# A change to a kernel

A Trainium2 kernel in raw Bass. Each change is traced through the code before it is run; then its result is given, and at the end why.

## The inputs

From the reference program:

~~~python
kernel_name = 'mk_vit_tower_cls_d1_tok_img768_r4_edfae6'
~~~

The reference program's inputs, by name, type and shape:

~~~text
x: float32 [16, 96, 96, 3]
cls_tok: float32 [1, 1, 192]
L0_tok_W: float32 [768, 192]
L0_tok_b: float32 [192]
L0_tok_pos_emb: float32 [36, 192]
L0_attn_w_attn: float32 [192, 576]
L0_attn_b_attn: float32 [576]
L0_attn_w_proj: float32 [192, 192]
L0_attn_b_proj: float32 [192]
L0_attn_w_mem: float32 [192, 384]
L0_attn_b_mem: float32 [384]
L0_attn_w_alpha: float32 [384, 192]
L0_attn_b_alpha: float32 [192]
L0_attn_memory_features: float32 [1, 100, 192]
L0_ffn_v_w: float32 [192]
L0_ffn_v_b: float32 []
L0_ffn_gate_w: float32 [192, 8]
L0_ffn_gate_b: float32 [8]
L0_ffn_w1: float32 [8, 192, 768]
L0_ffn_b1: float32 [8, 768]
L0_ffn_w2: float32 [8, 768, 192]
L0_ffn_b2: float32 [8, 192]
L0_ffn_out_w: float32 [2, 192]
L0_ffn_out_b: float32 [192]
L0_ffn_bk_scale: float32 [192]
~~~

## The kernel

This version passes the check below. Parts that the changes do not touch are left out, as marked.

~~~python
from contextlib import ExitStack
import concourse.bass as bass
from concourse import mybir
ALU = mybir.AluOpType
ACT = mybir.ActivationFunctionType
F32 = mybir.dt.float32
U32 = mybir.dt.uint32
I32 = mybir.dt.int32
BF16 = mybir.dt.bfloat16
AX_X = mybir.AxisListType.X
# ... lines 11 to 17 stand in the diff
    CK = patches.shape[0]
# ... lines 19 to 25 stand in the diff
    ROWS = [min(P, N - P * t) for t in range(T)]
    NB = (2 * N - E) // P + E
    DS = D + 2
    NW = 3
    FM = F // P
    U = B // 2
    with ExitStack() as ctx:
        def sb(name, shape, dt=F32):
            return ctx.enter_context(nc.sbuf_tensor(name, shape, dt))
        def sem(name):
            return ctx.enter_context(nc.semaphore(name))
        ps = ctx.enter_context(nc.psum_tensor("ps", [P, 8, 512], F32))
        psf = ps[:, :, :].rearrange("p a b -> p (a b)")
        at = 0
# ... lines 40 to 43 left out
        cst = sb("cst", [P, at])
        def const(name, rows=P):
            return cst[0:rows, named[name][0]:named[name][1]]
# ... lines 47 to 53 stand in the diff
        xn = sb("xn", [P, T, D])
        st6 = sb("st6", [P, T, 6])
        mv = sb("mv", [P, T, 2])
        eps = sb("eps", [P, T])
        half = sb("half", [P, T])
        rstd = sb("rstd", [P, T])
        xT = sb("xT", [P, 2, N])
        XR = B * 2 * S
        xrf = sb("xr", [P, 2 * XR + P])
        xr = xrf[:, 0:2 * XR].rearrange("p (m b r s) -> p m b r s", m=2, b=B, r=2)
# ... lines 64 to 69 left out
        wm = weights(2, 2 * D)
# ... lines 71 to 76 left out
        mid = sb("mid", [P, 2 * HH * N])
        kd = mid[:, :].rearrange("p (m j n) -> p m j n", m=2, j=HH)
        xg = mid[:, 0:NB * DS].rearrange("p (b n) -> p b n", b=NB)
        mf = sb("mf", [M, D])
        mT = sb("mT", [P, 2, M])
        mkd = sb("mkd", [P, 2, HH, M])
        mvz = sb("mvz", [P, NH, 32])
        NE_ = 4
        Eb = sb("Eb", [P, NE_, 512])
# ... lines 86 to 88 left out
        NPT = 3
        PTs = sb("PTs", [P, NPT, 512])
        vbd = sb("vbd", [P, 2, 2, D])
        aT = sb("aT", [P, 2, N])
        a1T = sb("a1T", [P, 2, N])
        th = sb("th", [H, 2, 2, P])
        df = sb("df", [H, 2, 2, P])
        fT = sb("fT", [P, 2, N])
        lg = sb("lg", [P, T, E])
        m8 = sb("m8", [P, T, 8])
        i8 = sb("i8", [P, T, 8], U32)
# ... lines 100 to 104 left out
        ohs = sb("ohs", [P, T, E], BF16)
        trib = sb("trib", [P, P], BF16)
        oneb = sb("oneb", [P, P], BF16)
# ... lines 108 to 114 left out
        ebi = sb("ebi", [1, NB], I32)
# ... lines 116 to 123 left out
        zero = sb("zero", [P, DS])
        comb = sb("comb", [P, 2, T, E])
        vrow = sb("vrow", [1, N])
        vrev = sb("vrev", [1, N])
# ... lines 128 to 133 left out
        one32 = sb("one32", [2 * B, 1])
# ... lines 135 to 139 left out
        ft = sb("ft", [B, 2, S])
        R = E + 3
        feats = sb("feats", [R, N])
# ... lines 143 to 161 stand in the diff
        s_mem = sem("memory_landed")
        s_wat = sem("attn_weights_landed")
        s_wal = sem("alpha_weights_landed")
        s_ow = sem("spec_weights_landed")
        s_set = sem("pool_setup")
        s_wz = sem("weight_rows_cleared")
        s_w1z = sem("expert_weight_rows_cleared")
        s_mt = sem("memory_transposed")
        s_mtc = sem("memory_transposed_copied")
        s_mkv = sem("memory_kv_ready")
        s_mkc = sem("memory_keys_spread")
        s_mvc = sem("memory_values_spread")
        s_xr_a = sem("tokens_repeated_by_act")
        s_xr_v = sem("tokens_repeated_by_dve")
        s_tok = sem("tokens_summed")
        s_h = sem("tokens_copied")
# ... lines 178 to 180 left out
        s_rstd = sem("rstd_ready")
        s_xn = sem("tokens_normalised")
        s_xt = sem("tokens_transposed")
        s_xtc_a = sem("tokens_copied_by_act")
        s_xtc_v = sem("tokens_copied_by_dve")
# ... lines 186 to 216 left out
        s_fe = sem("features_landed")
        s_owb = sem("spec_weights_scaled")
        s_lgz = sem("route_steps")
        s_eb = sem("block_experts_ready")
        s_sl = sem("slots_ready")
        s_cb = sem("shares_ready")
        s_ct = sem("shares_transposed")
        s_ctc = sem("shares_copied")
# ... lines 225 to 231 stand in the diff
        s_bt = sem("block_transposed")
        s_btc = sem("block_transposed_copied")
        s_h1 = sem("hidden_summed")
# ... lines 235 to 251 stand in the diff
        for u in range(U):
            UNITS.append(("self", u, 0))
            UNITS += [("mem", *divmod(j, 3)) for j in range(2 * u, min(2 * u + 2, 3 * T))]
# ... lines 255 to 257 left out
        for kind, _, _ in UNITS:
# ... lines 259 to 261 left out
        assert sum(1 for kind, _, _ in UNITS if kind == "mem") == 3 * T
# ... lines 263 to 267 left out
        LAST_UNIT = [max(i for i in range(NU) if UNITS[i][:1] + UNITS[i][1:2] == ("mem", t)
                         or i in SELF and 2 * S * UNITS[i][1] < P * t + ROWS[t]) for t in range(T)]
# ... lines 270 to 291 left out
        PAIRS = [-(-(P * t + ROWS[t]) // (2 * S)) for t in range(T)]
        def last_probs(i):
            return act_use["probs", i, 1 if UNITS[i][0] == "self" else 0]
        GROUPS = ((range(0, 3), slice(0, 3 * P)), (range(3, T), slice(3 * P, N)))
        assert 3 * P >= N2
        QK_BANK = ((4, 5, 6, 7), (1, 3, 0, 2))
        def group_bank(g, m):
            return ps[0:H, g + 2 * m, 0:GROUPS[g][1].stop - GROUPS[g][1].start]
        def token_half(a):
            return slice(a * N2, (a + 1) * N2)
        def repeated(m, a):
            b = slice(a * B // 2, (a + 1) * B // 2)
            return xr[:, m, b, :, :], xT[:, m, :].rearrange("p (b s) -> p b s", b=B)[:, b, None, :].broadcast_to([P, B // 2, 2, S])
        def unit_shape(i):
            kind, a, _ = UNITS[i]
            return (P, NH, S) if kind == "self" else (ROWS[a], 4, M)
# ... lines 308 to 314 stand in the diff
            m = ROWS[t]
            n = slice(P * t, P * t + m)
            eng.wait_ge(s_oc["self"], PAIRS[t])
            eng.wait_ge(s_oc["mem"], t + 1)
            eng.tensor_tensor(df[:, t % 2, :, 0:m], aT[0:H, :, n], a1T[0:H, :, n], ALU.subtract).then_inc(s_df, 1)
            eng.tensor_tensor(fT[0:H, :, n], aT[0:H, :, n], a1T[0:H, :, n], ALU.add).then_inc(s_df, 1)
        def blend(eng, t):
            m = ROWS[t]
            n = slice(P * t, P * t + m)
            eng.wait_ge(s_abr, act_use["blend", t] + 1)
            eng.wait_ge(s_df, 2 * t + 2)
            eng.tensor_tensor(df[:, t % 2, :, 0:m], th[:, t % 2, :, 0:m], df[:, t % 2, :, 0:m], ALU.mult).then_inc(s_fu, 1)
            eng.wait_ge(s_fu, t + 1)
# ... lines 328 to 337 stand in the diff
            sp.dma_start(mf[:, :], memory).then_inc(s_mem, 16)
            sp.dma_start(wsb[0:H, 0:first], weights_in[:, 0:first]).then_inc(s_wat, 16)
            sp.wait_ge(s_wz, 1)
            sp.dma_start(wsb[H:H + 1, 0:first], biases_in[:, 0:first]).then_inc(s_wat, 16)
            sp.dma_start(wsb[0:H, first:], weights_in[:, first:]).then_inc(s_wal, 16)
            sp.dma_start(wsb[H:H + 1, first:], biases_in[:, first:]).then_inc(s_wal, 16)
            sp.dma_start(ow[0:E, :], b2).then_inc(s_ow, 16)
            sp.dma_start(ow[E:E + 2, :], out_w).then_inc(s_ow, 16)
# ... lines 346 to 364 stand in the diff
                    sp.wait_ge(s_xg[b % 4], 16 * (b // 4))
                sp.dma_start(xg[:, b, :], xs_dram[bass.DynSlice(r, 1)].rearrange("b p n -> p (b n)")).then_inc(s_xg[b % 4], 16)
            for t in range(T):
                sp.wait_ge(s_dbr, dve_use["proj", t] + 1)
                sp.dma_start(sums[1 + P * t:1 + P * t + ROWS[t], :], h[0:ROWS[t], t, :]).then_inc(s_res, 16)
            sp.wait_ge(s_eb, 1)
            sp.wait_ge(s_w1z, 1)
            load_w1(0)
            sp.wait_ge(s_brow, 1)
# ... lines 374 to 397 stand in the diff
                pool.memset(dst, value).then_inc(s_set, 1)
# ... lines 399 to 417 stand in the diff
                pool.tensor_tensor(rstd[:, t0:t1], mv[:, t0:t1, 1], eps[:, t0:t1], ALU.add).then_inc(s_ve, 1)
                pool.wait_ge(s_ve, n + 1)
# ... lines 420 to 440 stand in the diff
                e = unit_tile(Eb[:, i % NE_, :], i)
                pool.tensor_tensor(e, e, rs[0:m, i % NE_, 0:nh, None].broadcast_to([m, nh, w]), ALU.mult).then_inc(s_pr, 1)
            def scatter(t, k):
                if t == 0:
                    pool.wait_ge(s_zs, 16)
                    pool.wait_ge(s_id, 1)
                pool.wait_ge(s_sl, t + 1)
                pool.wait_ge(s_xk, t + 1)
                pool.indirect_dma_start(out=xs_rows, out_offset=bass.IndirectOffsetOnAxis(ap=sli[0:ROWS[t], t, k:k + 1], axis=0),
                                        in_=xk[0:ROWS[t], k, t, :], in_offset=None).then_inc(s_sct, 16)
            for i in range(STEPS):
                for t in range(T):
                    if i == PROJ[t] + 1:
                        rstd_of(t, t + 1, len(GROUPS) + t)
# ... lines 455 to 463 left out
                        if i == RANK[t] + 1 + k:
                            scatter(t, k)
# ... lines 466 to 509 stand in the diff
                for j in range(HH):
                    act.activation(kd[:, 0, j, n], ps[:, QK_BANK[a][0], 0:N2], ACT.Copy, scale=headmask[:, j:j + 1]).then_inc(s_kc_a, 1)
                for m in range(2):
                    act.wait_ge(s_q, 2 * a + m + 1)
# ... lines 514 to 524 stand in the diff
                act.activation(e, e, ACT.Exp).then_inc(s_exp, 1)
            def copy_probs(i):
                kind, a, g = UNITS[i]
                for r in range(2 if kind == "self" else 1):
# ... lines 529 to 534 left out
                    if kind == "self":
                        act.activation(PTs[:, k % NPT, 0:3 * P], bank[:, 0:3 * P], ACT.Copy).then_inc(s_abr, 1)
                    else:
                        m = ROWS[a]
                        act.activation(PTs[:, k % NPT, :].rearrange("p (c m) -> p c m", c=4)[:, :, 0:m],
                                       bank.rearrange("p (c m) -> p c m", c=4)[:, :, 0:m], ACT.Copy).then_inc(s_abr, 1)
            def halves_bank(u, m):
                return ps[0:H, ACT_BANK[u % 3], 0:2 * P].rearrange("p (a m) -> p a m", a=2)[:, :, 0:m]
            def copy_heads(i):
                kind, a, g = UNITS[i]
                o = ps[0:H, O_BANK, O_COL[kind]:O_COL[kind] + 256].rearrange("p (a m) -> p a m", a=2)
                if kind == "self":
                    w = 2 * S
                    act.wait_ge(s_o, i + 1)
                    act.activation(aT[0:H, :, w * a:w * a + w], o[:, :, 0:w], ACT.Copy).then_inc(s_oc[kind], 1)
                elif g == 2:
                    m = ROWS[a]
                    act.wait_ge(s_o, i + 1)
                    act.activation(a1T[0:H, :, P * a:P * a + m], o[:, :, 0:m], ACT.Copy).then_inc(s_oc[kind], 1)
            def tanh(t):
# ... lines 555 to 558 left out
                act.activation(th[:, t % 2, :, 0:ROWS[t]], halves_bank(u, ROWS[t]), ACT.Tanh, scale=0.5).then_inc(s_abr, 1)
            def copy_tokens(t):
# ... lines 561 to 563 left out
                act.activation(xT[0:H, :, P * t:P * t + m], halves_bank(u, m), ACT.Copy).then_inc(s_abr, 1)
# ... lines 565 to 584 left out
            for b in range(NB):
                act.wait_ge(s_bt, b + 1)
                act.wait_ge(s_set, filled("XT"))
                act.activation(XT[0:H, b % 2, :, :], ps[0:H, 6 + b % 2, 0:256].rearrange("p (a m) -> p a m", a=2), ACT.Copy).then_inc(s_btc, 1)
                for n in range(2):
                    if n == 0 and b >= 2:
                        act.wait_ge(s_y, b - 1)
                    act.wait_ge(s_h1, 2 * b + n + 1)
                    act.activation(hT[:, b % 2, 3 * n:3 * n + 3, :], ps[:, 2 * (b % 2) + n, 0:3 * P].rearrange("p (f m) -> p f m", f=3),
# ... lines 594 to 599 stand in the diff
                step[s] += 1
                ins.then_inc(s, 1)
                dve.wait_ge(s, step[s])
            def moments(n, t):
                m = ROWS[t]
                dve.bn_stats(st6[0:m, t, :], h[0:m, t, :]).then_inc(s_st, 1)
                dve.wait_ge(s_st, T * n + t + 1)
                dve.bn_aggr(mv[0:m, t, :], st6[0:m, t, :]).then_inc(s_ag, 1)
            def normalise_group(g):
                dve.wait_ge(s_rstd, g + 1)
                for t in GROUPS[g][0]:
                    m = ROWS[t]
                    dve.tensor_scalar(xn[0:m, t, :], h[0:m, t, :], mv[0:m, t, 0:1], rstd[0:m, t:t + 1], ALU.subtract, ALU.mult).then_inc(s_xn, 1)
            dve.wait_ge(s_set, filled("mv"))
# ... lines 614 to 621 stand in the diff
                dve.tensor_copy(xT[0:H, 0, n], group_bank(g, 0)).then_inc(s_xtc_v, 1)
            dve.wait_ge(s_set, filled("xT"))
# ... lines 624 to 629 stand in the diff
                dve.tensor_copy(*repeated(1, a)).then_inc(s_xr_v, 1)
# ... lines 631 to 642 stand in the diff
                dve.wait_ge(s_dbf, u + 1)
                dve.tensor_reduce(mx[0:m, i % NE_, 0:nh], unit_tile(ps[:, DVE_BANK[u % 3], :], i), AX_X, ALU.max).then_inc(s_mx, 1)
            def shift(i):
# ... lines 646 to 650 left out
                dve.tensor_tensor(unit_tile(Eb[:, i % NE_, :], i), unit_tile(ps[:, DVE_BANK[u % 3], :], i),
                                  mx[0:m, i % NE_, 0:nh, None].broadcast_to([m, nh, w]), ALU.subtract).then_inc(s_dbr, 1)
            def sums(i):
                m, nh, w = unit_shape(i)
                dve.wait_ge(s_exp, i + 1)
                dve.tensor_reduce(sm[0:m, i % NE_, 0:nh], unit_tile(Eb[:, i % NE_, :], i), AX_X, ALU.add).then_inc(s_sum, 1)
# ... lines 657 to 660 left out
            def mask_values(i):
# ... lines 662 to 665 left out
                dve.tensor_tensor(vbd[:, u % 2, :, :], ps[:, V_BANK, 0:2 * D].rearrange("p (a n) -> p a n", a=2),
                                  vmask[:, None, :].broadcast_to([P, 2, D]), ALU.mult).then_inc(s_vc, 1)
            def project(t):
# ... lines 669 to 671 left out
                dve.scalar_tensor_tensor(out=h[0:m, t, :], in0=ps[0:m, DVE_BANK[u % 3], 0:D], scalar=0.5, in1=h[0:m, t, :],
                                         op0=ALU.mult, op1=ALU.add).then_inc(s_dbr, 1)
                dve.wait_ge(s_dbr, u + 1)
                moments(1, t)
            def normalise(t):
                m = ROWS[t]
                dve.wait_ge(s_rstd, len(GROUPS) + t + 1)
                dve.tensor_scalar(xk[0:m, 0, t, 0:D], h[0:m, t, :], mv[0:m, t, 0:1], rstd[0:m, t:t + 1], ALU.subtract, ALU.mult).then_inc(s_xn, 1)
            def choose(t):
# ... lines 681 to 683 left out
                dve.tensor_copy(lg[0:m, t, :], ps[0:m, DVE_BANK[u % 3], 0:E]).then_inc(s_dbr, 1)
# ... lines 685 to 687 left out
                dve.tensor_tensor(g1[:, t:t + 1], m8[:, t, 1:2], m8[:, t, 0:1], ALU.subtract).then_inc(s_g1, 1)
# ... lines 689 to 691 left out
                dve.tensor_tensor(ohs[:, t, :], oh[:, 0, t, :], oh[:, 1, t, :], ALU.add).then_inc(s_oh, 1)
# ... lines 693 to 696 left out
                ins = dve.tensor_tensor(rb[:, :], rank[:, 0:E], const("region"), ALU.add)
# ... lines 698 to 709 left out
            dve.tensor_copy(trib[:, :], const("before"))
            dve.wait_ge(s_set, len(FILLS))
# ... lines 712 to 740 left out
            route(dve.tensor_tensor(cmp8[:, :, :], nblk[:, None, :].broadcast_to([P, E, E]), const("through").rearrange("p (a e) -> p a e", a=E), ALU.mult))
# ... lines 742 to 744 left out
            dve.tensor_scalar(ebi[:, :], ebf[:, :], float(E - 1), None, ALU.min).then_inc(s_eb, 1)
            route(dve.tensor_tensor(gapb[:, :, :], cmpb[:, :, :], gap[:, None, :].broadcast_to([1, NB, E]), ALU.mult))
            route(dve.tensor_reduce(row_f[:, :], gapb[:, :, :], AX_X, ALU.add))
            route(dve.tensor_tensor(row_f[:, :], row_f[:, :], const("block", 1), ALU.add))
            dve.tensor_scalar(row_i[:, :], row_f[:, :], float(T * E), None, ALU.min).then_inc(s_brow, 1)
# ... lines 750 to 753 left out
            for k in range(2):
                route(dve.tensor_tensor(comb[:, k, :, :], oh[:, k, :, :], xk[:, k, :, D + 1:D + 2].broadcast_to([P, T, E]), ALU.mult))
            dve.tensor_tensor(comb[:, 0, :, :], comb[:, 0, :, :], comb[:, 1, :, :], ALU.add).then_inc(s_cb, 1)
            def copy_block(b):
                if b % 4 == 0:
                    n = slice(b, min(b + 4, NB))
                    for r in range(b, min(b + 4, NB)):
                        dve.wait_ge(s_xg[r % 4], 16 * (r // 4 + 1))
                    dve.tensor_scalar(slot_dummy[:, n], xg[:, n, D], 0.0, const("dummy"), ALU.is_equal, ALU.mult).then_inc(s_row, 1)
                    dve.wait_ge(s_row, b // 2 + 1)
# ... lines 764 to 771 stand in the diff
            dve.tensor_copy(feats[0:E, :], psf[0:E, 4 * 512:4 * 512 + N]).then_inc(s_ctc, 1)
            dve.wait_ge(s_ar, 32)
            link(dve.tensor_scalar(ar[:, :], ar[:, :], -2.0, None, ALU.add))
            link(dve.tensor_tensor(asg[:, :], ar[:, :], const("alternate", 2 * B), ALU.mult))
            dve.tensor_copy(dre[:, 0, 1:2], one32[:, :])
            link(dve.tensor_copy(dre[:, 0, 0:1], asg[:, 0:1]))
            for n in range(1, S):
# ... lines 779 to 781 left out
                link(dve.tensor_reduce(dn[:, :], dsq[:, :], AX_X, ALU.add))
                link(dve.reciprocal(dri[:, :], dn[:, :]))
                dve.tensor_scalar(dre[:, n, 0:1], dre[:, n - 1, 0:1], dri[:, 0:1], asg[:, n:n + 1], ALU.mult, ALU.add)
                link(dve.tensor_scalar(dre[:, n, 1:2], dre[:, n - 1, 1:2], dri[:, 0:1], 1.0, ALU.mult, ALU.add))
            dve.tensor_tensor(dre[:, :, 0], dre[:, :, 0], const("alternate", 2 * B), ALU.mult).then_inc(s_sn, 1)
            dve.wait_ge(s_bwd, 16)
            rev = bw[:, ::-1, :]
            link(dve.tensor_tensor(z[:, :, :], dre[0:B, :, :], rev, ALU.add))
            link(dve.tensor_tensor(z[:, :, 0], z[:, :, 0], ar[0:B, :], ALU.subtract))
            link(dve.tensor_scalar(z[:, :, 1], z[:, :, 1], -1.0, None, ALU.add))
            link(dve.tensor_tensor(zz[:, :, :], z[:, :, :], z[:, :, :], ALU.mult))
            link(dve.tensor_reduce(zn[:, :], zz[:, :, :], AX_X, ALU.add))
            link(dve.reciprocal(zr[:, :], zn[:, :]))
            link(dve.tensor_tensor(ft[:, :, :], z[:, :, :].rearrange("p s c -> p c s"), zr[:, None, :].broadcast_to([B, 2, S]), ALU.mult))
            dve.tensor_scalar(ft[:, :, :], ft[:, :, :], -10.0, 10.0, ALU.max, ALU.min).then_inc(s_z, 1)
# ... lines 797 to 814 stand in the diff
                pe.matmul(ps[0:m, 3 + t, 0:D], sel[:, P * t:P * t + m], sel[:, N:N + D], start=True, stop=False)
            for c in range(CK):
                pe.wait_ge(s_x[c], 16)
                for t in range(T):
                    m = ROWS[t]
# ... lines 820 to 836 stand in the diff
                    pe.wait_ge(s_xn, t + 1)
# ... lines 838 to 859 stand in the diff
            pe.wait_ge(s_qc, 4)
            pe.wait_ge(s_kc_a, 2 * HH)
            pe.wait_ge(s_kc_v, 2 * HH)
# ... lines 863 to 872 left out
            def scores(i):
# ... lines 874 to 881 left out
                else:
                    rows = ROWS[a]
# ... lines 884 to 950 left out
            def project_tile(t):
# ... lines 952 to 956 left out
                pe.matmul(o, fT[:, 1, n], wp[:, 1, :], start=False, stop=True).then_inc(s_dbf, 1)
            def turn(t):
# ... lines 959 to 962 left out
                pe.transpose(o[0:H, P:P + m], xk[0:m, 0, t, H:D], ident[0:m, 0:m]).then_inc(s_abf, 1)
            def gate(t):
# ... lines 965 to 969 left out
                pe.matmul(o, xT[:, 1, n], gv[:, 1, :], start=False, stop=True).then_inc(s_dbf, 1)
# ... lines 971 to 1017 left out
            def spread(b):
                pe.wait_ge(s_xg[b % 4], 16 * (b // 4 + 1))
                if b >= 2:
                    pe.wait_ge(s_btc, b - 1)
                for m in range(2):
                    ins = pe.transpose(ps[0:H, 6 + b % 2, P * m:P * m + P], xg[:, b, H * m:H * m + H], ident)
                ins.then_inc(s_bt, 1)
            def hidden(b):
                w = b % NW
                pe.wait_ge(s_w1[w], 32 * (b // NW + 1))
                pe.wait_ge(s_btc, b + 1)
                if b >= 2:
                    pe.wait_ge(s_ge, 2 * b - 2)
                for f in range(FM):
                    o = ps[:, 2 * (b % 2) + f // 3, P * (f % 3):P * (f % 3) + P]
                    pe.matmul(o, W1[:, w, 0, P * f:P * f + P], XT[:, b % 2, 0, :], start=True, stop=False)
                    ins = pe.matmul(o, W1[:, w, 1, P * f:P * f + P], XT[:, b % 2, 1, :], start=False, stop=True)
# ... lines 1035 to 1050 stand in the diff
                    spread(b + 1)
                hidden(b)
                if b == 0:
                    turn_shares()
                if b == 1:
# ... lines 1056 to 1072 stand in the diff
    from concourse import mybir as _mybir
    from concourse.bass_utils import run_bass_kernel_spmd as _run
    nc = _bacc.Bacc("TRN2", target_bir_lowering=False, num_devices=1)
    arrays, args = {}, []
    given = {name: _np.asarray(a, dtype=_np.float32) for name, a in inputs.items()}
    def give(name, a):
        a = _np.ascontiguousarray(a)
        arrays[f"in_{name}"] = a
        args.append(nc.dram_tensor(f"in_{name}", a.shape, _mybir.dt.from_np(a.dtype), kind="ExternalInput").ap())
    tokens, width = 16 * 37, 192
    x = given["x"].reshape(16, 6, 16, 6, 16, 3).transpose(2, 4, 5, 0, 1, 3).reshape(768, 16, 36)
    x = _np.concatenate([_np.zeros((768, 16, 1), _np.float32), x], axis=2).reshape(6, 128, tokens)
    give("patches", _np.concatenate([x, given["L0_tok_W"].reshape(6, 128, width)], axis=2))
    s = _np.arange(tokens)[None, :] % 37
    row = _np.arange(38)[:, None]
    where = _np.where(row < 36, s == row + 1, _np.where(row == 36, s == 0, s > 0)).astype(_np.float32)
    rows = _np.concatenate([given["L0_tok_pos_emb"], given["cls_tok"][0], given["L0_tok_b"][None, :]], axis=0)
    give("places", _np.concatenate([where, rows], axis=1))
    def halves(name, n):
        w = given[name].reshape(-1, 96, n)
        return w.transpose(1, 0, 2).reshape(96, -1)
    def last_half(name, halves_, n):
        return _np.concatenate([_np.zeros((1, (halves_ - 1) * n), _np.float32), given[name].reshape(1, n)], axis=1)
    give("weights", _np.concatenate([halves("L0_attn_w_mem", 384), halves("L0_attn_w_attn", 576), halves("L0_attn_w_alpha", 192),
                                     halves("L0_attn_w_proj", 192), halves("L0_ffn_gate_w", 8), halves("L0_ffn_v_w", 1)], axis=1))
    give("biases", _np.concatenate([last_half("L0_attn_b_mem", 2, 384), last_half("L0_attn_b_attn", 2, 576),
# ... lines 1099 to 1105 stand in the diff
    tables = {
        "ident": p == _np.arange(128),
        "headmask": p // 16 == _np.arange(6),
        "vmask": p // 37 == (_np.arange(192) // 16) % 2,
        "iota": e + 0 * p,
        "blocks_from": 128 * _np.arange(5) + 0 * p,
        "through": (e[None, :] <= e[:, None]).reshape(1, 64) + 0 * p,
        "block": _np.arange(17) + 0 * p,
        "no_token": 100 * (128 * _np.arange(5) + p >= 592),
        "before": p < _np.arange(128),
# ... lines 1116 to 1121 stand in the diff
    give("consts", consts)
    args.append(nc.dram_tensor("out_0", (16, 37, 192), _mybir.dt.float32, kind="ExternalOutput").ap())
    vit_block(nc, *args)
    r = _run(nc, [arrays], core_ids=[0])
    return r.results[0]["out_0"]
~~~

## The check

Each version is built for the chip and then run in the instruction-level simulator with its race detector on. The run must end, and the outputs must be finite and agree with the reference within bounds. A version can fail by a data race, a semaphore race, a deadlock, NaN or inf, wrong values, a read of memory that it has not written, or a refusal by the build. The simulator fills memory that was never written with NaN and refuses most reads of bytes that still belong to an earlier tile.

## Change 1, to the kernel above

~~~diff
--- before.py
+++ after.py
@@ -11,7 +11,7 @@
 P = 128
 CONSTS = (("ident", 128), ("headmask", 6), ("vmask", 192), ("iota", 8), ("blocks_from", 5), ("through", 64),
           ("block", 17), ("no_token", 5), ("before", 128), ("alternate", 37),
-          ("region", 8), ("token", 5), ("dummy", 1))
+          ("region", 8), ("token", 5), ("dummy", 1), ("column", 128))
 def vit_block(nc, patches, places, weights_in, biases_in, memory, w1, b1, w2, b2, out_w, out_b, bk_scale, consts, out):
     B, S, D = out.shape
     N = B * S
@@ -19,7 +19,7 @@
     N2 = N // 2
     NH, DH = 12, 16
     M = memory.shape[0]
-    E, _, F = w1.shape
+    E, F = b1.shape
     H = D // 2
     HH = NH // 2
     T = -(-N // P)
@@ -47,7 +47,7 @@
         ident = const("ident")
         headmask = const("headmask")
         vmask = const("vmask")
-        early = sb("early", [P, NW * 2 * F + NW * FM * D])
+        early = sb("early", [P, NW * 2 * F + E * FM * D])
         pT = sb("pT", [P, CK, N + D])
         sel = sb("sel", [S + 1, N + D])
         h = sb("h", [P, T, D])
@@ -143,19 +143,24 @@
         ow = sb("ow", [R, D])
         bk = sb("bk", [R, D])
         W1 = early[:, 0:NW * 2 * F].rearrange("p (w a f) -> p w a f", w=NW, a=2)
-        W2 = early[:, NW * 2 * F:NW * 2 * F + NW * FM * D].rearrange("p (w m n) -> p w m n", w=NW, m=FM)
+        W2 = early[:, NW * 2 * F:].rearrange("p (e m n) -> p e m n", e=E, m=FM)
         XT = sb("XT", [P, 2, 2, P])
-        hT = sb("hT", [P, 2, FM, P])
-        ysb = sb("ysb", [P, 3, D])
-        acc = sb("acc", [P, T, D])
+        spare = mid[:, NB * DS:]
+        hT = spare[:, 0:2 * FM * P].rearrange("p (k f m) -> p k f m", k=2, f=FM)
+        ysb = spare[:, 2 * FM * P:2 * FM * P + 3 * D].rearrange("p (k n) -> p k n", k=3)
+        acc = spare[:, 2 * FM * P + 3 * D:2 * FM * P + (3 + T) * D].rearrange("p (t n) -> p t n", t=T)
         xk = pT[:, :, :].rearrange("p c n -> p (c n)")[:, 0:2 * T * DS].rearrange("p (k t n) -> p k t n", k=2, t=T)
+        pick = pT[:, :, :].rearrange("p c n -> p (c n)")[:, 2 * T * DS:2 * T * (DS + P)].rearrange("p (k t n) -> p k t n", k=2, t=T)
         slot_dummy = sb("slot_dummy", [P, NB])
+        gone = sb("gone", [P, 2])
         slot_row = sb("slot_row", [P, NB], U32)
         xs_dram = nc.dram_tensor("slots_in", [T * E + 1, P, DS], F32).ap()
         xs_rows = xs_dram.rearrange("b p n -> (b p) n")
         sums = nc.dram_tensor("sums", [1 + N + P, D], F32).ap()
-        side = nc.dram_tensor("side", [1 + N + P, D], F32).ap()
-        SIDE = range(1, 9, 2)
+        LAST = (NB - 2, NB - 1)
+        FIN_BANK = (2, 3, 6, 7, 4 + LAST[0] % 2)
+        def final_sum(t):
+            return ps[0:ROWS[t], FIN_BANK[t], 0:D]
         s_cst = sem("consts_landed")
         s_x = [sem(f"patches_landed{i}") for i in range(CK)]
         s_pos = sem("positions_landed")
@@ -225,7 +230,7 @@
         s_zs = sem("slots_cleared")
         s_sct = sem("tokens_scattered")
         s_w1 = [sem(f"hidden_weights_landed{i}") for i in range(NW)]
-        s_w2 = [sem(f"output_weights_landed{i}") for i in range(NW)]
+        s_w2 = sem("output_weights_landed")
         s_xg = [sem(f"block_tokens_landed{i}") for i in range(4)]
         s_oh = sem("one_hots_ready")
         s_brow = sem("block_rows_ready")
@@ -235,17 +240,17 @@
         s_ge = sem("gelu_ready")
         s_y = sem("block_out_summed")
         s_yc = sem("block_out_copied")
-        s_sp = sem("spectral_summed")
-        s_ba = sem("residual_ready")
         s_id = sem("token_rows_written")
         s_xk = sem("payloads_ready")
         s_dr = sem("dummy_rows_cleared")
         s_res = sem("residual_written")
         s_row = sem("slot_rows_ready")
         s_add = sem("block_added")
-        s_side = sem("block_added_aside")
-        s_sld = sem("side_sums_landed")
-        s_acc = sem("spectral_added")
+        s_pick = sem("picks_ready")
+        s_sld = sem("sums_landed")
+        s_fin = sem("last_sums_ready")
+        s_acc = sem("tokens_finished")
+        s_warm = sem("warm_tile_cleared")
         s_out = sem("out_written")
         block = ctx.enter_context(nc.Block())
         UNITS = []
@@ -308,7 +313,7 @@
         def unit_tile(buf, i):
             m, nh, w = unit_shape(i)
             return buf[0:m, 0:nh * w].rearrange("p (h w) -> p h w", h=nh)
-        FILLS = "mv eps half mT xT mvz q xrf Eb bk one32 lg m8 i8 ohs oneb aT a1T fT XT feats zero".split()
+        FILLS = "mv eps half bk zero mT xT mvz q xrf Eb one32 lg m8 i8 ohs oneb aT a1T fT XT feats".split()
         def filled(name):
             return FILLS.index(name) + 1
         def half_blend(eng, t):
@@ -328,10 +333,10 @@
             eng.tensor_tensor(fT[0:H, :, n], fT[0:H, :, n], df[:, t % 2, :, 0:m], ALU.add).then_inc(s_ft, 1)
         @block.sync
         def _(sp):
-            sp.dma_start(cst[:, :], consts).then_inc(s_cst, 16)
             sp.dma_start(sel[:, :], places).then_inc(s_pos, 16)
             for c in range(CK):
                 sp.dma_start(pT[:, c, :], patches[c]).then_inc(s_x[c], 16)
+            sp.dma_start(cst[:, :], consts).then_inc(s_cst, 16)
             def row(dst, src, s):
                 sp.dma_start(dst, src.rearrange("(a n) -> a n", a=1)).then_inc(s, 16)
             first = 10 * D
@@ -346,19 +351,19 @@
             row(ow[E + 2:E + 3, :], out_b, s_ow)
             sp.wait_ge(s_set, filled("bk"))
             sp.dma_start(bk[E:R, :], bk_scale.rearrange("(a n) -> a n", a=1).broadcast_to([3, D])).then_inc(s_ow, 16)
+            sp.wait_ge(s_set, filled("zero"))
+            sp.dma_start(xs_rows.rearrange("(p b) n -> p b n", p=P), zero[:, None, :].broadcast_to([P, T * E + 1, DS])).then_inc(s_zs, 16)
+            sp.dma_start(sums[1 + N:, :], zero[:, 0:D]).then_inc(s_dr, 16)
+            for k in range(4):
+                e = slice(E // 4 * k, E // 4 * (k + 1))
+                sp.dma_start(W2[:, e, :, :], w2[:, e, :, :]).then_inc(s_w2, 16)
             def load_w1(b):
                 w = b % NW
                 e = nc.sync.value_load(ebi[0:1, b:b + 1], min_val=0, max_val=E - 1)
                 if b >= NW:
                     sp.wait_ge(s_h1, 2 * (b - NW + 1))
-                sp.dma_start(W1[0:H, w, :, :], w1[bass.DynSlice(e, 1)].rearrange("e (a p) f -> p (e a) f", p=H)).then_inc(s_w1[w], 16)
+                sp.dma_start(W1[0:H, w, :, :], w1[bass.DynSlice(e, 1)].rearrange("e p (a f) -> p (e a) f", a=2)).then_inc(s_w1[w], 16)
                 sp.dma_start(W1[H:H + 1, w, 1, :], b1[bass.DynSlice(e, 1)]).then_inc(s_w1[w], 16)
-            def load_w2(b):
-                w = b % NW
-                e = nc.sync.value_load(ebi[0:1, b:b + 1], min_val=0, max_val=E - 1)
-                if b >= NW:
-                    sp.wait_ge(s_y, b - NW + 1)
-                sp.dma_start(W2[:, w, :, :], w2[bass.DynSlice(e, 1)].rearrange("e (m p) n -> p (e m) n", p=P)).then_inc(s_w2[w], 16)
             def load_tokens(b):
                 r = nc.sync.value_load(row_i[0:1, b:b + 1], min_val=0, max_val=T * E)
                 if b >= 4:
@@ -374,24 +379,20 @@
             sp.wait_ge(s_sct, 16 * 2 * T)
             load_tokens(0)
             load_tokens(1)
-            load_w2(0)
             load_w1(1)
             load_tokens(2)
-            load_w2(1)
             load_w1(2)
             for b in range(3, NB):
                 load_tokens(b)
                 load_w1(b)
-                load_w2(b - 1)
-                if b == 12:
-                    sp.wait_ge(s_side, 16 * len(SIDE))
-                    sp.dma_start(acc[:, 0:T - 1, :], side[1:1 + P * (T - 1), :].rearrange("(t p) n -> p t n", p=P)).then_inc(s_sld, 16)
-                    sp.dma_start(acc[0:ROWS[T - 1], T - 1, :], side[1 + P * (T - 1):1 + N, :]).then_inc(s_sld, 16)
-            load_w2(NB - 1)
-            sp.wait_ge(s_add, 16 * (NB - len(SIDE)))
-            sp.wait_ge(s_acc, 32)
-            sp.dma_start(out.rearrange("b s d -> (b s) d"), sums[1:1 + N, :]).then_inc(s_out, 16)
-            sp.wait_ge(s_out, 16)
+            sp.wait_ge(s_add, 16 * LAST[0])
+            sp.dma_start(acc[:, 0:T - 1, :], sums[1:1 + P * (T - 1), :].rearrange("(t p) n -> p t n", p=P)).then_inc(s_sld, 16)
+            sp.dma_start(acc[0:ROWS[T - 1], T - 1, :], sums[1 + P * (T - 1):1 + N, :]).then_inc(s_sld, 16)
+            rows = out.rearrange("b s d -> (b s) d")
+            for t in range(T):
+                sp.wait_ge(s_acc, t + 1)
+                sp.dma_start(rows[P * t:P * t + ROWS[t], :], acc[0:ROWS[t], t, :]).then_inc(s_out, 16)
+            sp.wait_ge(s_out, 16 * T)
         @block.gpsimd
         def _(pool):
             def fill(dst, value):
@@ -399,19 +400,28 @@
             fill(mv[:, :, :], 1.0)
             fill(eps[:, :], 1e-5)
             fill(half[:, :], -0.5)
+            fill(bk[:, :], 1.0)
+            fill(zero[:, :], 0.0)
             fill(mT[:, :, :], 1.0)
             fill(xT[:, :, :], 1.0)
             fill(mvz[:, :, :], 0.0)
             fill(q[:, :, N:N + 64], 0.0)
             fill(xrf[:, 2 * XR:2 * XR + P], 0.0)
             fill(Eb[:, :, 4 * M:], 0.0)
-            fill(bk[:, :], 1.0)
             fill(one32[:, :], 1.0)
             fill(lg[:, :, :], 0.0)
             fill(m8[:, :, :], 0.0)
             fill(i8[:, :, :], 0)
             fill(ohs[:, :, :], 0.0)
             fill(oneb[:, :], 1.0)
+            pool.wait_ge(s_set, filled("oneb"))
+            for rows in (aT, a1T, fT, XT):
+                fill(rows[H:P], 2.0 if rows is fT else 1.0)
+            pool.wait_ge(s_set, filled("XT"))
+            fill(feats[:, :], 1.0)
+            pool.wait_ge(s_set, filled("feats"))
+            pool.memset(W1[H:P, :, :, :], 0.0).then_inc(s_w1z, 1)
+            pool.wait_ge(s_w1z, 1)
             def rstd_of(t0, t1, n):
                 pool.wait_ge(s_ag, t1 if n < len(GROUPS) else T + t1)
                 pool.wait_ge(s_set, filled("half"))
@@ -420,21 +430,9 @@
                 pool.tensor_tensor(rstd[:, t0:t1], rstd[:, t0:t1], half[:, t0:t1], ALU.pow).then_inc(s_rstd, 1)
             for g, (tiles, _) in enumerate(GROUPS):
                 rstd_of(tiles[0], tiles[-1] + 1, g)
-            pool.wait_ge(s_rstd, len(GROUPS))
-            for rows in (aT, a1T, fT, XT):
-                fill(rows[H:P], 2.0 if rows is fT else 1.0)
-            pool.wait_ge(s_set, filled("XT"))
-            fill(feats[:, :], 1.0)
-            fill(zero[:, :], 0.0)
-            pool.wait_ge(s_set, filled("zero"))
-            pool.dma_start(xs_rows.rearrange("(p b) n -> p b n", p=P), zero[:, None, :].broadcast_to([P, T * E + 1, DS])).then_inc(s_zs, 16)
-            pool.dma_start(sums[1 + N:, :], zero[:, 0:D]).then_inc(s_dr, 16)
-            pool.dma_start(side[1:1 + P * T, :].rearrange("(p t) n -> p t n", t=T), zero[:, None, 0:D].broadcast_to([P, T, D])).then_inc(s_dr, 16)
-            pool.dma_start(side[1 + P * T:, :], zero[0:N + P - P * T, 0:D]).then_inc(s_dr, 16)
+            pool.wait_ge(s_cst, 16)
+            pool.wait_ge(s_tok, T)
             pool.tensor_copy(xk[:, :, :, D], const("token")[:, None, :].broadcast_to([P, 2, T])).then_inc(s_id, 1)
-            pool.wait_ge(s_id, 1)
-            pool.memset(W1[H:P, :, :, :], 0.0).then_inc(s_w1z, 1)
-            pool.wait_ge(s_w1z, 1)
             def divide(i):
                 m, nh, w = unit_shape(i)
                 pool.wait_ge(s_ri, i + 1)
@@ -466,44 +464,41 @@
             pool.wait_ge(s_vrc, 2)
             for r, v in enumerate((vrow, vrev)):
                 pool.dma_start(ar[B * r:B * r + B, :], v[:, :].rearrange("p (b s) -> p b s", b=B)).then_inc(s_ar, 16)
-            def added(b):
-                return len([a for a in range(b) if (a in SIDE) == (b in SIDE)])
             def add_blocks(b0, b1_):
                 for b in range(b0, b1_):
-                    to, s_to = (side, s_side) if b in SIDE else (sums, s_add)
-                    if added(b):
-                        pool.wait_ge(s_to, 16 * added(b))
+                    if b:
+                        pool.wait_ge(s_add, 16 * b)
                     pool.wait_ge(s_row, 2 * (b // 4 + 1))
                     pool.wait_ge(s_yc, b + 1)
-                    pool.indirect_dma_start(out=to, out_offset=bass.IndirectOffsetOnAxis(ap=slot_row[:, b:b + 1], axis=0),
-                                            in_=ysb[:, b % 3, :], in_offset=None, compute_op=ALU.add).then_inc(s_to, 16)
+                    pool.indirect_dma_start(out=sums, out_offset=bass.IndirectOffsetOnAxis(ap=slot_row[:, b:b + 1], axis=0),
+                                            in_=ysb[:, b % 3, :], in_offset=None, compute_op=ALU.add).then_inc(s_add, 16)
             pool.wait_ge(s_res, 16 * T)
-            pool.wait_ge(s_dr, 48)
+            pool.wait_ge(s_dr, 16)
             add_blocks(0, 9)
             pool.wait_ge(s_sn, 1)
             pool.dma_start(bw[:, :, :], dre[B:2 * B, :, :]).then_inc(s_bwd, 16)
+            add_blocks(9, 11)
             pool.wait_ge(s_z, 1)
             for r in range(2):
                 pool.dma_start(feats[E + r:E + r + 1, :].rearrange("p (b s) -> p b s", b=B), ft[:, r, :]).then_inc(s_fe, 16)
-            add_blocks(9, 12)
-            pool.wait_ge(s_ba, T)
-            pool.wait_ge(s_add, 16 * added(12))
-            pool.dma_start(sums[1:1 + P * (T - 1), :].rearrange("(t p) n -> p t n", p=P), acc[:, 0:T - 1, :], accum_op=ALU.add).then_inc(s_acc, 16)
-            pool.dma_start(sums[1 + P * (T - 1):1 + N, :], acc[0:ROWS[T - 1], T - 1, :], accum_op=ALU.add).then_inc(s_acc, 16)
-            pool.wait_ge(s_acc, 32)
-            add_blocks(12, NB)
+            add_blocks(11, LAST[0])
         @block.scalar
         def _(act):
+            act.wait_ge(s_mt, 1)
+            act.wait_ge(s_set, filled("mT"))
+            act.activation(mT[0:H, :, :], ps[0:H, 0, 0:256].rearrange("p (a m) -> p a m", a=2)[:, :, 0:M], ACT.Copy).then_inc(s_mtc, 1)
             for t in range(T):
                 act.wait_ge(s_tok, t + 1)
                 act.activation(h[0:ROWS[t], t, :], ps[0:ROWS[t], 3 + t, 0:D], ACT.Copy).then_inc(s_h, 1)
+            act.wait_ge(s_cst, 16)
+            act.wait_ge(s_mkv, 1)
+            for j in range(HH):
+                act.activation(mkd[:, :, j, :], ps[:, 1, 0:256].rearrange("p (a m) -> p a m", a=2)[:, :, 0:M], ACT.Copy,
+                               scale=headmask[:, j:j + 1]).then_inc(s_mkc, 1)
             act.wait_ge(s_set, filled("xT"))
             for g, (tiles, n) in enumerate(GROUPS):
                 act.wait_ge(s_xt, tiles[-1] + 1)
                 act.activation(xT[0:H, 1, n], group_bank(g, 1), ACT.Copy).then_inc(s_xtc_a, 1)
-            act.wait_ge(s_mt, 1)
-            act.wait_ge(s_set, filled("mT"))
-            act.activation(mT[0:H, :, :], ps[0:H, 0, 0:256].rearrange("p (a m) -> p a m", a=2)[:, :, 0:M], ACT.Copy).then_inc(s_mtc, 1)
             for a in range(2):
                 n = token_half(a)
                 act.wait_ge(s_k, 2 * a + 1)
@@ -514,11 +509,6 @@
                     act.activation(q[:, m, n], ps[:, QK_BANK[a][2 + m], 0:N2], ACT.Copy).then_inc(s_qc, 1)
                 act.wait_ge(s_xtc_v, a + 1)
                 act.activation(*repeated(0, a), ACT.Copy).then_inc(s_xr_a, 1)
-                if a == 0:
-                    act.wait_ge(s_mkv, 1)
-                    for j in range(HH):
-                        act.activation(mkd[:, :, j, :], ps[:, 2, 0:256].rearrange("p (a m) -> p a m", a=2)[:, :, 0:M], ACT.Copy,
-                                       scale=headmask[:, j:j + 1]).then_inc(s_mkc, 1)
             def exps(i):
                 act.wait_ge(s_dbr, dve_use["scores", i] + 1)
                 e = unit_tile(Eb[:, i % NE_, :], i)
@@ -594,6 +584,7 @@
                                    ACT.Gelu_apprx_tanh).then_inc(s_ge, 1)
         @block.vector
         def _(dve):
+            dve.memset(PTs[:, 0, :], 0.0).then_inc(s_warm, 1)
             dve.memset(wsb[H:P, :], 0.0).then_inc(s_wz, 1)
             step = {s_sv: 0, s_lgz: 0, s_tk: 0}
             def link(ins, s=s_sv):
@@ -614,8 +605,12 @@
             for t in range(T):
                 dve.wait_ge(s_h, t + 1)
                 moments(0, t)
-                if t == 3:
-                    normalise_group(0)
+            normalise_group(0)
+            dve.wait_ge(s_mkv, 2)
+            dve.wait_ge(s_set, filled("mvz"))
+            mvv = ps[0:M, 3, 0:D].rearrange("p (j a d) -> p j a d", a=2, d=DH)
+            for a in range(2):
+                dve.tensor_copy(mvz[0:M, a::2, DH * a:DH * a + DH], mvv[:, :, a, :]).then_inc(s_mvc, 1)
             def copy_group(g):
                 tiles, n = GROUPS[g]
                 dve.wait_ge(s_xt, tiles[-1] + 1)
@@ -624,6 +619,7 @@
             copy_group(0)
             normalise_group(1)
             copy_group(1)
+            dve.wait_ge(s_cst, 16)
             for a in range(2):
                 n = token_half(a)
                 dve.wait_ge(s_xtc_a, a + 1)
@@ -631,12 +627,6 @@
                 dve.wait_ge(s_k, 2 * a + 2)
                 for j in range(HH):
                     dve.tensor_scalar(kd[:, 1, j, n], ps[:, QK_BANK[a][1], 0:N2], headmask[:, j:j + 1], None, ALU.mult).then_inc(s_kc_v, 1)
-                if a == 0:
-                    dve.wait_ge(s_mkv, 2)
-                    dve.wait_ge(s_set, filled("mvz"))
-                    mvv = ps[0:M, 0, 0:D].rearrange("p (j a d) -> p j a d", a=2, d=DH)
-                    for a in range(2):
-                        dve.tensor_copy(mvz[0:M, a::2, DH * a:DH * a + DH], mvv[:, :, a, :]).then_inc(s_mvc, 1)
             def maxima(i):
                 m, nh, w = unit_shape(i)
                 u = dve_use["scores", i]
@@ -764,8 +754,7 @@
                     dve.tensor_tensor(slot_row[:, n], xg[:, n, D], slot_dummy[:, n], ALU.add).then_inc(s_row, 1)
                 dve.wait_ge(s_y, b + 1)
                 if b >= 3:
-                    a = b - 3
-                    dve.wait_ge(s_side if a in SIDE else s_add, 16 * len([c for c in range(a + 1) if (c in SIDE) == (a in SIDE)]))
+                    dve.wait_ge(s_add, 16 * (b - 2))
                 dve.tensor_scalar(ysb[:, b % 3, :], ps[:, 4 + b % 2, 0:D], xg[:, b, D + 1:D + 2], None, ALU.mult).then_inc(s_yc, 1)
             dve.wait_ge(s_ct, 1)
             dve.wait_ge(s_set, filled("feats"))
@@ -797,18 +786,23 @@
             dve.wait_ge(s_ow, 64)
             dve.tensor_tensor(ow[:, :], ow[:, :], bk[:, :], ALU.mult).then_inc(s_owb, 1)
             for b in range(9, NB):
-                if b == 12:
-                    for t in range(T):
-                        m = ROWS[t]
-                        dve.wait_ge(s_sp, t + 1)
-                        dve.wait_ge(s_sld, 32)
-                        dve.tensor_tensor(acc[0:m, t, :], ps[0:m, 6 + t % 2, 256:256 + D], acc[0:m, t, :], ALU.add).then_inc(s_ba, 1)
                 copy_block(b)
+                if b == LAST[0]:
+                    dve.wait_ge(s_xg[LAST[1] % 4], 16 * (LAST[1] // 4 + 1))
+                    dve.tensor_scalar(gone[:, :], xg[:, LAST[0]:, D], -1.0, None, ALU.add).then_inc(s_pick, 1)
+                    dve.wait_ge(s_pick, 1)
+                    for k in range(2):
+                        for t in range(T):
+                            dve.tensor_scalar(pick[:, k, t, :], const("column"), gone[:, k:k + 1], float(-P * t), ALU.subtract, ALU.is_equal).then_inc(s_pick, 1)
+            dve.wait_ge(s_sld, 32)
+            for t in range(T):
+                dve.wait_ge(s_fin, t + 1)
+                dve.tensor_tensor(acc[0:ROWS[t], t, :], final_sum(t), acc[0:ROWS[t], t, :], ALU.add).then_inc(s_acc, 1)
         @block.tensor
         def _(pe):
-            pe.wait_ge(s_cst, 16)
-            for _ in range(4):
-                pe.matmul(ps[:, 7, 0:3 * P], ident, cst[:, 0:3 * P], start=True, stop=True)
+            pe.wait_ge(s_warm, 1)
+            for _ in range(5):
+                pe.matmul(ps[:, 2, 0:2 * P], PTs[:, 0, 0:P], PTs[:, 0, 0:2 * P], start=True, stop=True)
             pe.wait_ge(s_pos, 16)
             for t in range(T):
                 m = ROWS[t]
@@ -820,17 +814,26 @@
                     ins = pe.matmul(ps[0:m, 3 + t, 0:D], pT[:, c, P * t:P * t + m], pT[:, c, N:N + D], start=False, stop=(c == CK - 1))
                     if c == CK - 1:
                         ins.then_inc(s_tok, 1)
-            def memory_products():
-                pe.wait_ge(s_mtc, 1)
-                pe.wait_ge(s_xtc_a, 1)
-                for m in range(2):
-                    o = ps[:, 2, 128 * m:128 * m + M]
-                    pe.matmul(o, wm[:, 0, H * m:H * m + P], mT[:, 0, :], start=True, stop=False)
-                    ins = pe.matmul(o, wm[:, 1, H * m:H * m + P], mT[:, 1, :], start=False, stop=True)
-                ins.then_inc(s_mkv, 1)
-                pe.matmul(ps[0:M, 0, 0:D], mT[:, 0, :], wm[:, 0, D:2 * D], start=True, stop=False)
-                pe.matmul(ps[0:M, 0, 0:D], mT[:, 1, :], wm[:, 1, D:2 * D], start=False, stop=True).then_inc(s_mkv, 1)
+                if c == CK - 2:
+                    pe.wait_ge(s_mem, 16)
+                    pe.wait_ge(s_cst, 16)
+                    for m in range(2):
+                        ins = pe.transpose(ps[0:H, 0, 128 * m:128 * m + M], mf[:, H * m:H * m + H], ident[0:M, 0:M])
+                    ins.then_inc(s_mt, 1)
+            pe.wait_ge(s_wat, 32)
+            pe.wait_ge(s_mtc, 1)
+            for m in range(2):
+                o = ps[:, 1, 128 * m:128 * m + M]
+                pe.matmul(o, wm[:, 0, H * m:H * m + P], mT[:, 0, :], start=True, stop=False)
+                ins = pe.matmul(o, wm[:, 1, H * m:H * m + P], mT[:, 1, :], start=False, stop=True)
+            ins.then_inc(s_mkv, 1)
+            pe.wait_ge(s_h, 1)
+            pe.matmul(ps[0:M, 3, 0:D], mT[:, 0, :], wm[:, 0, D:2 * D], start=True, stop=False)
+            pe.matmul(ps[0:M, 3, 0:D], mT[:, 1, :], wm[:, 1, D:2 * D], start=False, stop=True).then_inc(s_mkv, 1)
             for g, (tiles, _) in enumerate(GROUPS):
+                if g == 1:
+                    pe.wait_ge(s_mkc, HH)
+                    pe.wait_ge(s_mvc, 2)
                 for t in tiles:
                     m = ROWS[t]
                     c = P * (t - tiles[0])
@@ -838,22 +841,11 @@
                     for a in range(2):
                         ins = pe.transpose(group_bank(g, a)[:, c:c + m], xn[0:m, t, H * a:H * a + H], ident[0:m, 0:m])
                     ins.then_inc(s_xt, 1)
-            pe.wait_ge(s_mem, 16)
-            pe.wait_ge(s_xtc_v, 1)
-            for m in range(2):
-                ins = pe.transpose(ps[0:H, 0, 128 * m:128 * m + M], mf[:, H * m:H * m + H], ident[0:M, 0:M])
-            ins.then_inc(s_mt, 1)
-            pe.wait_ge(s_wat, 32)
             pe.wait_ge(s_h, T)
             for a in range(2):
-                if a == 1:
-                    memory_products()
                 pe.wait_ge(s_xtc_a, a + 1)
                 pe.wait_ge(s_xtc_v, a + 1)
                 for b, col in enumerate((D, D + H, 0, H)):
-                    if (a, b) == (1, 2):
-                        pe.wait_ge(s_mvc, 2)
-                        pe.wait_ge(s_mkc, HH)
                     o = ps[:, QK_BANK[a][b], 0:N2]
                     pe.matmul(o, wa[:, 0, col:col + P], xT[:, 0, token_half(a)], start=True, stop=False)
                     pe.matmul(o, wa[:, 1, col:col + P], xT[:, 1, token_half(a)], start=False, stop=True).then_inc(s_k if b < 2 else s_q, 1)
@@ -1035,16 +1027,35 @@
                     if f % 3 == 2:
                         ins.then_inc(s_h1, 1)
             def outputs(b):
-                w = b % NW
+                e = nc.tensor.value_load(ebi[0:1, b:b + 1], min_val=0, max_val=E - 1)
                 if b >= 2:
                     pe.wait_ge(s_yc, b - 1)
-                pe.wait_ge(s_w2[w], 16 * (b // NW + 1))
                 o = ps[:, 4 + b % 2, 0:D]
                 for f in range(FM):
                     if f % 3 == 0:
                         pe.wait_ge(s_ge, 2 * b + f // 3 + 1)
-                    ins = pe.matmul(o, hT[:, b % 2, f, :], W2[:, w, f, :], start=(f == 0), stop=(f == FM - 1))
+                    ins = pe.matmul(o, hT[:, b % 2, f, :], W2[:, bass.DynSlice(e, 1), f, :].rearrange("p e n -> p (e n)"), start=(f == 0), stop=(f == FM - 1))
                 ins.then_inc(s_y, 1)
+            def picked(k):
+                pe.wait_ge(s_pick, 1 + T * (k + 1))
+                pe.wait_ge(s_yc, LAST[k] + 1)
+                for t in range(T):
+                    m = ROWS[t]
+                    ins = pe.matmul(final_sum(t), pick[:, k, t, 0:m], ysb[:, LAST[k] % 3, :], start=False, stop=(k == 1))
+                    if k == 1:
+                        ins.then_inc(s_fin, 1)
+            def spectral():
+                pe.wait_ge(s_owb, 1)
+                pe.wait_ge(s_fe, 32)
+                pe.wait_ge(s_ge, 2 * LAST[1])
+                pe.wait_ge(s_btc, NB)
+                for t in range(T):
+                    m = ROWS[t]
+                    if t == T - 1:
+                        pe.wait_ge(s_yc, LAST[0] + 1)
+                    pe.matmul(final_sum(t), feats[:, P * t:P * t + m], ow[:, :], start=True, stop=False)
+            pe.wait_ge(s_eb, 1)
+            pe.wait_ge(s_w2, 64)
             spread(0)
             for b in range(NB):
                 if b + 1 < NB:
@@ -1056,17 +1067,10 @@
                     pe.wait_ge(s_ctc, 1)
                 if b >= 1:
                     outputs(b - 1)
-                if b == 12:
-                    pe.wait_ge(s_owb, 1)
-                    pe.wait_ge(s_fe, 32)
-                    for t in range(T):
-                        m = ROWS[t]
-                        if t >= 2:
-                            pe.wait_ge(s_ba, t - 1)
-                        pe.wait_ge(s_btc, 14)
-                        pe.matmul(ps[0:m, 6 + t % 2, 256:256 + D], feats[:, P * t:P * t + m], ow[:, :], start=True, stop=True).then_inc(s_sp, 1)
-                    pe.wait_ge(s_ba, T)
+            spectral()
+            picked(0)
             outputs(NB - 1)
+            picked(1)
 def kernel(**inputs):
     import numpy as _np
     import concourse.bacc as _bacc
@@ -1099,7 +1103,10 @@
                                     last_half("L0_attn_b_alpha", 4, 192), last_half("L0_attn_b_proj", 2, 192),
                                     last_half("L0_ffn_gate_b", 2, 8), last_half("L0_ffn_v_b", 2, 1)], axis=1))
     give("memory", given["L0_attn_memory_features"][0])
-    for name in ("w1", "b1", "w2", "b2", "out_w", "out_b", "bk_scale"):
+    give("w1", given["L0_ffn_w1"].reshape(8, 2, 96, 768).transpose(0, 2, 1, 3).reshape(8, 96, 1536))
+    give("b1", given["L0_ffn_b1"])
+    give("w2", given["L0_ffn_w2"].reshape(8, 6, 128, 192).transpose(2, 0, 1, 3))
+    for name in ("b2", "out_w", "out_b", "bk_scale"):
         give(name, given[f"L0_ffn_{name}"])
     p = _np.arange(128)[:, None]
     e = _np.arange(8)
@@ -1116,6 +1123,7 @@
         "region": 640 * e + 0 * p,
         "token": 128 * _np.arange(5) + p + 1,
         "dummy": 593 + p,
+        "column": _np.arange(128) + 0 * p,
         "alternate": 1 - 2 * (_np.arange(37) % 2) + 0 * p,
     }
     consts = _np.concatenate([tables[name] for name, _ in CONSTS], axis=1).astype(_np.float32)
~~~

### Trace

1. Inventory, in diff order.
- CONSTS gains `column` (128). `E, F = b1.shape`. `early` grows to hold all 8 experts of W2.
- hT, ysb and acc move into `mid` behind xg. `pick` aliases pT behind xk. `gone`, LAST and FIN_BANK are new; side and SIDE go.
- Semaphores: s_w2 becomes a single one; s_pick, s_fin and s_warm are added; s_sp, s_ba and s_side are removed.
- FILLS is reordered. Sync issues cst after the patches, clears slots and dummy rows, loads W2 in 4 parts, and ends with per-tile output.
- Pool does all fills and the W1 clear before rstd; adds cover blocks 0..14.
- Memory products move before the transposes (banks 0, 1, 3); ACT and DVE follow.
- DVE builds picks and final sums; PE warms on PTs, indexes W2 dynamically, and runs spectral and picked.
- Host layouts of w1 and w2 change.

2. Sizes: N=592, T=5, ROWS=128×4 and 80, NB=17, DS=194, F=768, FM=6. `early` holds 4608+9216=13824 floats. `mid` holds 7104; xg takes 3298, leaving 3806; hT 1536 + ysb 576 + acc 960 = 3072 fits. pT holds 4704; pick ends at 2·5·322=3220. Net growth is 23040−12288+512+8 = 11272 bytes. Several allocations are left out, so the SBUF total cannot be formed; the printed buffers come to roughly 200 KB against 208 KiB usable.

3. Fills: is any `filled(name)` now early? The pool sequence is mv, eps, half, bk, zero, mT, xT, mvz, q, xrf, Eb, one32, lg, m8, i8, ohs, oneb, then aT, a1T, fT, XT, feats. It matches FILLS name for name. None of these waits on another engine, so Sync's `filled("zero")` (5) cannot block. The W1 clear precedes s_w1z, and Sync waits `s_w1z` before load_w1(0), so the b1 row lands after it.

4. The xk token column aliases pT. The removed s_rstd wait had covered PE's reads of pT only through the s_ag waits ahead of it in `rstd_of`, which stay. The replacement `pool.wait_ge(s_tok, T)` rises on the c=5 matmuls, the last patch reads; matmuls complete in program order. The dropped s_id wait survives in scatter for t=0. Constants are covered by `pool.wait_ge(s_cst, 16)`.

5. Warm-up: DVE writes all of PTs slot 0 and raises s_warm; PE reads columns 0..255 into bank 2. Bank 2 is next written by PE itself. ACT's later PTs write follows PE signals raised after these matmuls. No unwritten operand.

6. Memory path on PE. After c=4, transposes go to bank 0, while token groups occupy 3..7. ACT's first work waits s_mt, copies mT, then copies h. PE waits s_wat 32 and s_mtc, writes bank 1, then waits s_h 1 before overwriting bank 3 (token tile 0). Could ACT and PE wait in a ring? PE needs only s_mtc and s_h, both ahead of ACT's s_mkv wait. DVE's s_mkv 2 wait likewise sits after all moments and normalise_group(0). No ring.

7. Bank reuse: group 0 uses banks 0 and 2; bank 0 is free by s_mtc. Group 1 uses 1 and 3; `s_mkc` HH and `s_mvc` 2 close ACT's and DVE's reads. QK a=0 uses 4..7 after s_h 5; a=1 uses 1, 3, 0, 2 after s_xtc_a 2 and s_xtc_v 2, so every group copy is done. headmask is guarded by s_cst on ACT and on DVE. The Trainium skill's bank rule for PSUM collisions is met by these waits.

8. W2: four DMAs on s_w2, waited only at the full 64, so a partial increment cannot mislead; the Trainium skill says only the full count means landed. PE also waits s_eb before reading ebi through value_load. The index stays in 0..7. `"p e n -> p (e n)"` merges a size-1 dim of foreign stride, and load_tokens already does that with `"b p n -> p (b n)"`. Host w2 transposed (2,0,1,3) gives W2[p,e,m,n] = w2[e,128m+p,n]; w1 as [e,p,(a f)] matches its load. hT replaces the kd bytes only after s_h1, which PE raises after all scores.

9. Is s_add consistent when adds stop at block 14? The last copy waits: block 15 needs 16·13, block 16 needs 16·14; both are below 240. Block 15 uses ysb slot 0 (last used by block 12, 13 adds), block 16 slot 1 (block 13, 14 adds). Pool: add_blocks(9,11) needs s_yc 11; DVE passes s_z before copy_block(9), and copies 9 and 10 need adds up to 8. After s_z the features load. No cycle. The calls of copy_block(0..8) are in lines left out.

10. Picks: gone = token row −1. The comparison is j − gone == −128t, hence gone = j+128t. Empty slots give −1 and match nothing. DVE waits for xg 16 (80 on s_xg[0]); Sync's load of block 16 needs no later PE step. s_pick reaches 1, 6, 11; picked waits exactly 6 and 11, with s_yc 16 and 17.

11. Final banks 2, 3, 6, 7, 5. Hidden 15 used 2 and 3: s_ge 32 covers gelu through block 15. Hidden 16 uses 0 and 1. Spread 15 and 16 used 7 and 6: s_btc 17. Output 15 used bank 5: s_yc 16. Output 16 uses bank 4. Each final bank gets start=True from spectral, then two start=False adds over the same m partitions, with no other start in that bank. DVE reads tile t after s_fin t+1, while PE proceeds in other banks.

12. End: Sync waits s_add 240, loads sums to acc (s_sld 32), DVE adds, and each output DMA follows s_acc t+1; s_out 80 equals five DMAs. sums hold residual plus blocks 0..14; the PSUM holds spectral plus blocks 15 and 16, so every contribution is counted once.

13. Weighing: no printed fault is found. The riskiest new access is the PSUM reuse by spectral, closed by `pe.wait_ge(s_ge, 2 * LAST[1])`, `pe.wait_ge(s_btc, NB)` and the s_yc wait. Residual risk lies in total SBUF space and the dynamic matmul operand at build. The forecast is a pass.

Verdict before the run: it passes the check (chance of passing: 82 in 100).

### Result

The version passed the check.

## Why change 1 passed

A near version failed with a data race:

~~~text
RaceCondition: Serialization hazard (Pool instruction with Q7 core 6 writing SBUF partitions 96-111 then Pool instruction with Q7 core 0 writing SBUF partitions 96-111): the earlier instruction is Pool instruction #21 and engine Pool is only synchronized with Pool instructions through #4 when the current instruction issues; two Q7 cores both reading, or both writing, the same 16 SBUF partitions at the same time can corrupt data and hang the Pool engine (seen on trn2 hardware). Make the Pool engine wait for the earlier instruction's completion before it issues the current one.
Earlier instruction:
[cut]
~~~

From that version to this one:

~~~diff
--- before.py
+++ after.py
@@ -159,7 +159,7 @@
         sums = nc.dram_tensor("sums", [1 + N + P, D], F32).ap()
         LAST = (NB - 2, NB - 1)
-        FIN_BANK = (2, 2, 3, 3, 7)
+        FIN_BANK = (2, 3, 6, 7, 4 + LAST[0] % 2)
         def final_sum(t):
-            return ps[0:ROWS[t], FIN_BANK[t], D * (t % 2):D * (t % 2) + D]
+            return ps[0:ROWS[t], FIN_BANK[t], 0:D]
         s_cst = sem("consts_landed")
         s_x = [sem(f"patches_landed{i}") for i in range(CK)]
@@ -415,4 +415,5 @@
             fill(ohs[:, :, :], 0.0)
             fill(oneb[:, :], 1.0)
+            pool.wait_ge(s_set, filled("oneb"))
             for rows in (aT, a1T, fT, XT):
                 fill(rows[H:P], 2.0 if rows is fT else 1.0)
@@ -1051,5 +1052,7 @@
                 for t in range(T):
                     m = ROWS[t]
-                    pe.matmul(final_sum(t), feats[:, P * t:P * t + m], ow[:, :], start=(t % 2 == 0), stop=False)
+                    if t == T - 1:
+                        pe.wait_ge(s_yc, LAST[0] + 1)
+                    pe.matmul(final_sum(t), feats[:, P * t:P * t + m], ow[:, :], start=True, stop=False)
             pe.wait_ge(s_eb, 1)
             pe.wait_ge(s_w2, 64)
~~~

The easiest place to break is Pool's reordered fill list. Fills such as `fill(oneb[:, :], 1.0)` start at partition 0, so Q7 core 6 writes partitions 96-111. Fills of `rows[H:P]` start at partition H = 96, so core 0 writes partitions 96-111.

Before the change, `pool.wait_ge(s_rstd, len(GROUPS))` stood between the two kinds. The change moves the four partial fills ahead of `rstd_of` and drops that wait. `pool.wait_ge(s_set, filled("oneb"))` replaces it: `s_set` must reach 17, which takes all seventeen fills up to `oneb`.

The near version lacks that line. Its message names core 6, then core 0, writing 96-111, with Pool synchronized only through instruction #4 when the later one issues. The pair is likely a whole-partition fill and the `aT` fill; the operands are cut.

Deciding rule: Pool must wait for the earlier instruction before a different core writes the same 16 partitions. It comes from the message, with cores counted from the operand's start partition. The Trainium skill separately says that consecutive Pool instructions are not a barrier between cores. On the way back to start 0, `pool.wait_ge(s_w1z, 1)` holds the `rstd_of` operations behind the `W1[H:P]` clear.

On a chip. No chip run of this version is shown, and a pass in the simulator leaves that open.

The trace in hindsight. The trace reached a pass without closing the real Pool risk. Step 3 recited the fill order and asked about `filled` counts, blocking and the W1 clear; it never noted the start partitions or the `filled("oneb")` wait. Step 4: "The removed s_rstd wait had covered PE's reads of pT" is incomplete, since that wait also separated the start-0 fills from the start-96 fills. Steps 9 to 11 decided the final sums: 208 and 224 against 240, picks 6 and 11, banks 2, 3, 6, 7, 5; all recount correctly. Step 13 names the `spectral` reuse as riskiest, while the near run failed on Pool. The run settles the doubts over SBUF space and the dynamic matmul operand. Step 2's "roughly 200 KB" is too high for the printed buffers, which sum to under 190 KB per partition; the left-out ones come on top.

To carry over. When Pool writes are moved, compare the start partitions of neighbouring instructions: if different Q7 cores then write the same 16 partitions, find a Pool wait on the earlier one's completion, especially where a removed wait supplied it.
